# A change to a kernel

A Trainium2 kernel in raw Bass. Each change is traced through the code before it is run; then its result is given, and at the end why.

## The inputs

From the reference program:

~~~python
kernel_name = 'mk_seq_postln_d1_jaxref_r8_9871b7'
_drawn_inputs = setup_inputs
def setup_inputs(seed: int=0):
    np.random.seed(seed)
    _w = jnp.asarray
    def _L0_attn_setup():
        import jax, jax.numpy as jnp
        import numpy as np
        N_LAYER = 12
        N_HEAD = 16
        N_EMBD = 128
        key = jax.random.key(seed)
        k0, k1, k2 = jax.random.split(key, 3)
        B, T, C = (4, 256, N_EMBD)
        inputs_embeds = jax.random.normal(k0, (B, T, C), dtype=jnp.float32)
        Wqkv = jax.random.normal(k1, (N_LAYER, 3 * C, C), dtype=jnp.float32) * 0.0002
        bqkv = jnp.zeros((N_LAYER, 3 * C), dtype=jnp.float32)
        Wproj = jax.random.normal(k2, (N_LAYER, C, C), dtype=jnp.float32) * 0.0002
        bproj = jnp.zeros((N_LAYER, C), dtype=jnp.float32)
        return {'inputs_embeds': inputs_embeds, 'Wqkv': Wqkv, 'bqkv': bqkv, 'Wproj': Wproj, 'bproj': bproj}
    _L0_attn_in = _L0_attn_setup()
    def _L0_ffn_setup():
        import jax, jax.numpy as jnp
        import numpy as np
        DIM = 128
        HIDDEN = 384
        SCALE = 1.0 / 127.0
        def _dequant(w_int, dtype):
            return w_int.astype(dtype) * jnp.asarray(SCALE, dtype)
        key = jax.random.key(seed)
        k_x, k_g, k_u, k_d = jax.random.split(key, 4)
        x = jax.random.normal(k_x, (4, 256, DIM), dtype=jnp.float32)
        w_gate = jax.random.randint(k_g, (HIDDEN, DIM), -127, 128, dtype=jnp.int32)
        w_up = jax.random.randint(k_u, (HIDDEN, DIM), -127, 128, dtype=jnp.int32)
        w_down = jax.random.randint(k_d, (DIM, HIDDEN), -127, 128, dtype=jnp.int32)
        return {'x': x, 'w_gate': w_gate, 'w_up': w_up, 'w_down': w_down}
    _L0_ffn_in = _L0_ffn_setup()
    _d = {'L0_attn_inputs_embeds': _L0_attn_in['inputs_embeds'], 'L0_attn_Wqkv': _L0_attn_in['Wqkv'], 'L0_attn_bqkv': _L0_attn_in['bqkv'], 'L0_attn_Wproj': _L0_attn_in['Wproj'], 'L0_attn_bproj': _L0_attn_in['bproj'], 'L0_ffn_w_gate': _L0_ffn_in['w_gate'], 'L0_ffn_w_up': _L0_ffn_in['w_up'], 'L0_ffn_w_down': _L0_ffn_in['w_down']}
    _x0 = _d['L0_attn_inputs_embeds']
    _d['L0_attn_inputs_embeds'] = jax.random.normal(jax.random.fold_in(jax.random.key(seed), 1), (16, 256, 128), dtype=_x0.dtype)
    del _x0
    return _d
def setup_inputs(seed=0):
    import zlib
    import numpy as np
    out = dict(_drawn_inputs(seed))
    spreads = {'L0_attn_bqkv': (0.0, 0.8), 'L0_attn_bproj': (0.0, 0.1)}
    factors = {'L0_attn_Wqkv': 8.0, 'L0_attn_Wproj': 8.0}
    for name, (base, spread) in spreads.items():
        noise = np.random.default_rng([zlib.crc32(name.encode()), seed]).standard_normal(out[name].shape)
        drawn = base * np.exp(spread * noise) if base else spread * noise
        out[name] = jnp.asarray(drawn.astype(out[name].dtype))
    for name, factor in factors.items():
        out[name] = (out[name] * factor).astype(out[name].dtype)
    return out
~~~

## The kernel

This version passes the check below. Parts that the changes do not touch are left out, as marked.

~~~python
from contextlib import ExitStack
import numpy as np
import concourse.bass as bass
from concourse import mybir
F32 = mybir.dt.float32
F32R = mybir.dt.float32r
I32 = mybir.dt.int32
ALU = mybir.AluOpType
ACT = mybir.ActivationFunctionType
AX_X = mybir.AxisListType.X
P = 128
LAYERS = 12
BATCHES = 16
T = 256
HEADS = 16
HEAD = P // HEADS
QUAD = 32
QUADS = P // QUAD
ROWS = 3 * QUAD
GROUPS = 4
GB = BATCHES // GROUPS
PAIRS = BATCHES // 2
HIDDEN = 384
HC = HIDDEN // P
TILES = BATCHES * T // P
CT = 4
# ... lines 27 to 32 stand in the diff
BQ = (QUADS + 3) * P
BK, BV, BP = BQ + QUAD, BQ + 2 * QUAD, BQ + 3 * QUAD
WCOLS = BP + 1
C_ID, C_PROJ, C_BLK, C_HOT, C_OWN = 0, P, 2 * P, 2 * P + QUAD, 2 * P + QUAD + BATCHES
C_ONE = C_OWN + QUADS
CCOLS = C_ONE + 1
S_H, S_B, S_MU, SCOLS = 0, P, 2 * P, 2 * P + 2
def build(nc, x_tok, x_chan, weights, ffn_weights, consts, out):
    x_v = x_tok.rearrange("(t p) c -> p t c", p=P)
    out_v = out.rearrange("(n t p) c -> n p t c", p=P, t=CT)
    with ExitStack() as ctx:
        def sb(name, shape, dt=F32):
            return ctx.enter_context(nc.sbuf_tensor(name, shape, dt))
        def sem(name):
# ... lines 47 to 64 stand in the diff
        ident = cst[:, C_ID:C_ID + P]
        project = cst[:, C_PROJ:C_PROJ + P]
        blk = cst[:, C_BLK:C_BLK + QUAD]
        one_hot = cst[:, C_HOT:C_HOT + BATCHES]
        own_quad = cst[:, C_OWN:C_OWN + QUADS]
        xt = sb("xt", [P, TILES, P + 1])
        xchan = sb("xchan", [P, BATCHES * T])
        gram_raw = sb("gram_raw", [P, BATCHES, P + 1])
        gram = sb("gram", [P, BATCHES, P])
        state_hi = sb("state_hi", [P, BATCHES, SCOLS], F32R)
        state_lo = sb("state_lo", [P, BATCHES, SCOLS], F32R)
        state_hi_f = state_hi[:].bitcast(F32)
        state_lo_f = state_lo[:].bitcast(F32)
        step = sb("step", [P, BATCHES, P])
# ... lines 79 to 87 stand in the diff
        bqp = sb("bqp", [P, BATCHES, QUAD])
        mbq = sb("mbq", [P, BATCHES])
        rows = sb("rows", [P, 2 * QUAD])
        kdiag = sb("kdiag", [P, BATCHES, QUAD])
        vdiag = sb("vdiag", [P, QUADS, QUAD])
        shift = sb("shift", [P, BATCHES])
        mu_wide = sb("mu_wide", [P, 3 * BATCHES])
        mu = mu_wide[:, BATCHES:2 * BATCHES]
        mu_first, mu_second = mu_wide[:, BATCHES:3 * BATCHES], mu_wide[:, 0:2 * BATCHES]
        mu0 = sb("mu0", [P, BATCHES])
        neg_mu0 = sb("neg_mu0", [P, BATCHES])
# ... lines 99 to 106 stand in the diff
        wd = fw[:, 2 * HIDDEN:].rearrange("p (j c) -> p j c", j=HC)
        fw_int = sb("fw_int", [P, 3 * HIDDEN], I32)
        wd_mean = sb("wd_mean", [P, HC])
        low_most = sb("low_most", [P, 1])
        low_flag = sb("low_flag", [1, 1], I32)
        wp_mean = sb("wp_mean", [P, 1])
        wp_cent = sb("wp_cent", [P, P])
# ... lines 114 to 141 left out
        x_in = [sem(f"x_in{i}") for i in range(PAIRS)]
# ... lines 143 to 145 left out
        w_in = [sem("w_in0"), sem("w_in1")]
# ... lines 147 to 154 left out
        kdiag_ready = sem("kdiag_ready")
        centre_done = sem("centre_done")
        b_set = sem("b_set")
        ffn_chain = sem("ffn_chain")
        wd_summed = sem("wd_summed")
        wd_meaned = sem("wd_meaned")
# ... lines 161 to 167 stand in the diff
        mu_hi_set = sem("mu_hi_set")
        mu_split = sem("mu_split")
        mean_done = sem("mean_done")
        mean_full_ready = sem("mean_full_ready")
        mean_hi_ready = sem("mean_hi_ready")
        mean_rows_ready = sem("mean_rows_ready")
        mean_diag_ready = [sem(f"mean_diag_ready{g}") for g in range(GROUPS)]
# ... lines 175 to 177 left out
        m_done = sem("m_done")
        m_ready = sem("m_ready")
        bqp_ready = sem("bqp_ready")
# ... lines 181 to 191 stand in the diff
        step_lo_ready = sem("step_lo_ready")
        h_done = sem("h_done")
        h_hi_ready = sem("h_hi_ready")
# ... lines 195 to 197 left out
        b_lo_ready = sem("b_lo_ready")
        bsum_ready = sem("bsum_ready")
        wp_chain = sem("wp_chain")
        nu_part_ready = sem("nu_part_ready")
        nub_done = sem("nub_done")
        nub_ready = sem("nub_ready")
# ... lines 204 to 226 left out
        def group(tile, g):
            return tile[:, GB * g:GB * (g + 1), :]
        def loop(eng, count):
            return nc.Fori(0, count, engines=(eng.engine,), hint_back_edge=True)
        def every_layer(layer):
            for k in range(LAYERS):
                layer(k % 2, lambda per, count, k=k: per * k + count, k == LAYERS - 1, k == 0)
        def products(k):
# ... lines 235 to 240 stand in the diff
            return eng.tensor_tensor(
                mean_diag[:, GB * g:GB * (g + 1), :],
                mean_rows_f[:, 0:P].unsqueeze(1).to_broadcast([ROWS, GB, P]),
                one_hot[0:ROWS, GB * g:GB * (g + 1)].unsqueeze(2).to_broadcast([ROWS, GB, P]), ALU.mult)
        SECOND, THIRD = slice(QUAD, 2 * QUAD), slice(2 * QUAD, ROWS)
        halves = (slice(0, CT // 2), slice(CT // 2, CT))
# ... lines 247 to 249 left out
        def _(sp):
            per = TILES // PAIRS
            for i in range(0, PAIRS, 2):
                sp.dma_start(xt[:, per * i:per * (i + 1), 0:P], x_v[:, per * i:per * (i + 1), :]).then_inc(x_in[i], 16)
            for s in range(2):
# ... lines 255 to 263 stand in the diff
                sp.dma_start(out_v[bass.ds(c, 1), :, :, :].rearrange("a p t c -> (a p) t c"),
                             o[:, bass.ds(c * (CT * P), CT * P)].rearrange("p (t c) -> p t c", t=CT)).then_inc(out_done, 16)
            for h in range(2):
                sp.wait_ge(o_ready, CHUNKS + 1 + h)
                sp.dma_start(out_v[CHUNKS - 1][:, halves[h], :],
                             o[:, (CHUNKS - 1) * CT * P:].rearrange("p (t c) -> p t c", t=CT)[:, halves[h], :]).then_inc(out_done, 16)
            sp.wait_ge(out_done, 16 * (CHUNKS + 1))
        @block.gpsimd
        def _(pool):
# ... lines 273 to 275 left out
            nc.gpsimd.memset(state_lo_f[:, :, S_B:SCOLS], 0.0).then_inc(b_lo_ready, PAIRS)
            nc.gpsimd.memset(minus_half[:, :], -0.5).then_inc(o_ready, 1)
            def centre(c, slot):
                nc.gpsimd.tensor_tensor(
                    xc[:, slot, :].rearrange("p (b t) -> p b t", b=2),
# ... lines 281 to 290 stand in the diff
                    spread_means(nc.gpsimd, 3).then_inc(mean_diag_ready[3], 1)
                if last:
                    pool.wait_ge(b_lo_ready, at(PAIRS, PAIRS))
                    pool.wait_ge(kdiag_ready, at(2, 2))
                    for g in range(GROUPS):
                        nc.gpsimd.tensor_tensor(group(bsum, g), state_hi_f[:, GB * g:GB * (g + 1), S_B:S_B + P],
                                                state_lo_f[:, GB * g:GB * (g + 1), S_B:S_B + P],
                                                ALU.add).then_inc(bsum_ready, 1)
                    return
                for g in range(GROUPS):
                    pool.wait_ge(step_hi_ready, at(GROUPS, g + 1))
                    nc.gpsimd.tensor_tensor(group(step_lo, g), group(step, g), group(step_hi_f, g),
                                            ALU.subtract).then_inc(step_lo_ready, 1)
                if first:
                    pool.wait_ge(ffn_chain, 2)
                    nc.gpsimd.tensor_tensor(wgu_lo[:, :], fw[:, 0:2 * HIDDEN], wgu_hi[:, :].bitcast(F32),
                                            ALU.subtract).then_inc(ffn_w_ready, 1)
# ... lines 308 to 347 left out
        def _(act):
            per = TILES // PAIRS
            for i in range(1, PAIRS, 2):
                act.dma_start(xt[:, per * i:per * (i + 1), 0:P], x_v[:, per * i:per * (i + 1), :]).then_inc(x_in[i], 16)
                if i == 1:
                    act.dma_start(cst[:, :], consts).then_inc(cst_in, 16)
            act.dma_start(fw_int[:, :], ffn_weights).then_inc(fw_in, 16)
            act.wait_ge(warm_set, 1)
            nc.scalar.activation(silu_first[:, :], warm[:, 0:1], ACT.Silu)
            for pair in range(PAIRS):
                act.wait_ge(gram_done, pair + 1)
# ... lines 359 to 366 stand in the diff
                if first:
                    act.wait_ge(mean_rows_ready, 2)
# ... lines 369 to 377 stand in the diff
                    act.wait_ge(step_ready, at(GROUPS, g + 1))
                    nc.scalar.copy(group(step_hi, g), group(step, g)).then_inc(step_hi_ready, 1)
# ... lines 380 to 392 stand in the diff
                    two = pair_banks(e)
                    act.wait_ge(u_done, at(PAIRS, e + 1))
                    nc.scalar.copy(gram[:, 2 * e:2 * e + 2, :], ps[:, two, 0:P]).then_inc(gram_ready, 1)
                    nc.scalar.copy(state_hi[:, 2 * e:2 * e + 2, S_B:S_B + P], ps[:, two, P:2 * P]).then_inc(b_hi_ready, 1)
                    if first and e == 4:
                        act.wait_ge(fw_in, 16)
                        nc.scalar.copy(fw[:, 0:2 * HIDDEN], fw_int[:, 0:2 * HIDDEN]).then_inc(ffn_chain, 1)
                if first:
                    nc.scalar.mul(fw[:, 2 * HIDDEN:], fw_int[:, 2 * HIDDEN:], SCALE_W).then_inc(wd_scaled, 1)
                    act.wait_ge(ffn_chain, 1)
                    nc.scalar.copy(wgu_hi[:, :], fw[:, 0:2 * HIDDEN]).then_inc(ffn_chain, 1)
            every_layer(layer)
            def nub_copy(g):
                act.wait_ge(nub_done, g + 1)
                nc.scalar.copy(group(nu_b, g), products(NUB_BANKS[g])).then_inc(nub_ready, 1)
# ... lines 408 to 440 left out
        def _(dve):
# ... lines 442 to 456 left out
            def layer(s, at, last, first):
# ... lines 458 to 465 left out
                for h in range(2):
                    nc.vector.tensor_tensor(kdiag[:, n * h:n * (h + 1), :],
                                            rows[:, 0:QUAD].unsqueeze(1).to_broadcast([P, n, QUAD]),
                                            one_hot[:, n * h:n * (h + 1)].unsqueeze(2).to_broadcast([P, n, QUAD]),
                                            ALU.mult).then_inc(kdiag_ready, 1)
                if first:
                    dve.wait_ge(mean_rows_done, 1)
                    nc.vector.tensor_copy(mean_rows[:, 0:P], ps[0:ROWS, MEAN_BANK, 0:P]).then_inc(mean_hi_ready, 1)
                    nc.vector.tensor_copy(mean_full[SECOND, 0:P], ps[SECOND, MEAN_BANK, 0:P]).then_inc(mean_full_ready, 1)
                    nc.vector.tensor_scalar(mean_rows[:, P:2 * P], ps[0:ROWS, MEAN_BANK, 0:P], -1.0, None,
                                            ALU.mult).then_inc(mean_hi_ready, 1)
                    nc.vector.tensor_scalar(mean_full[THIRD, P:2 * P], ps[THIRD, MEAN_BANK, 0:P], -1.0, None,
                                            ALU.mult).then_inc(mean_full_ready, 1)
                    dve.wait_ge(mean_hi_ready, 2)
                    for r, cols, k in ((SECOND, slice(0, P), 1), (THIRD, slice(P, 2 * P), 2)):
                        dve.wait_ge(mean_full_ready, k)
                        nc.vector.tensor_tensor(mean_rows[r, cols], mean_full[r, cols], mean_rows_f[r, cols],
                                                ALU.subtract).then_inc(mean_rows_ready, 1)
                    dve.wait_ge(mean_rows_ready, 2)
                    for g in range(2):
                        spread_means(nc.vector, g).then_inc(mean_diag_ready[g], 1)
                if s == 1 and at(1, 0) == 1:
                    dve.wait_ge(wd_scaled, 1)
                    nc.vector.tensor_reduce(wd_mean[:, :], wd, AX_X, ALU.add).then_inc(wd_summed, 1)
                    dve.wait_ge(wd_summed, 1)
                    nc.vector.tensor_scalar(wd_mean[:, :], wd_mean[:, :], 1.0 / P, None, ALU.mult).then_inc(wd_meaned, 1)
# ... lines 492 to 498 stand in the diff
                if at(1, 0) == LAYERS - 2:
                    dve.wait_ge(w_in[1 - s], 16 * LAYERS // 2)
                    nc.vector.tensor_reduce(wp_mean[:, :], w[:, 1 - s, WP:WP + P], AX_X, ALU.add).then_inc(wp_chain, 1)
                    dve.wait_ge(wp_chain, 1)
                    nc.vector.tensor_scalar(wp_mean[:, :], wp_mean[:, :], 1.0 / P, None, ALU.mult).then_inc(wp_chain, 1)
                    dve.wait_ge(wp_chain, 2)
                    nc.vector.tensor_scalar(wp_cent[:, :], w[:, 1 - s, WP:WP + P], wp_mean[:, :], None,
                                            ALU.subtract).then_inc(wp_chain, 1)
                if not last:
                    nc.vector.tensor_copy(state_hi[:, :, S_MU], mu).then_inc(mu_hi_set, 1)
                    dve.wait_ge(mu_hi_set, at(1, 1))
                    nc.vector.tensor_tensor(state_lo[:, :, S_MU], mu, state_hi_f[:, :, S_MU],
                                            ALU.subtract).then_inc(mu_split, 1)
# ... lines 512 to 559 stand in the diff
                for g in range(GROUPS):
# ... lines 561 to 567 stand in the diff
                for e in range(PAIRS):
                    two = pair_banks(e)
                    dve.wait_ge(b_hi_ready, at(PAIRS, e + 1))
                    nc.vector.tensor_tensor(mu[:, 2 * e:2 * e + 2], ps[:, two, S_MU], shift[:, 2 * e:2 * e + 2],
                                            ALU.add).then_inc(mu_ready, 1)
                    nc.vector.tensor_tensor(state_lo[:, 2 * e:2 * e + 2, S_B:S_B + P], ps[:, two, P:2 * P],
# ... lines 574 to 581 stand in the diff
                dve.wait_ge(a_done, g + 1)
                nc.vector.tensor_tensor(group(a_cent, g), products(A_BANKS[g]),
                                        project.unsqueeze(1).to_broadcast([P, GB, P]), ALU.add).then_inc(a_ready, 1)
            a_part(0)
            a_part(1)
            def z_part(c, n, slot):
                dve.wait_ge(z_done, n + 1)
                nc.vector.tensor_tensor(
                    z[:, slot].rearrange("p (b t) c -> p b t c", b=2),
                    ps[:, Z_BANK, :].rearrange("p (b t c) -> p b t c", b=2, t=2),
                    nu_b[:, bass.ds(c * 2, 2), :].unsqueeze(2).to_broadcast([P, 2, 2, P]), ALU.add).then_inc(z_ready, 1)
            def var_part(n, tile, ready, y_first, square, var, var_ready, ve, ve_ready):
# ... lines 594 to 599 left out
                nc.vector.tensor_scalar(ve[:, :], var[:, :], 1.0 / P, EPS, ALU.mult, ALU.add).then_inc(ve_ready, 1)
# ... lines 601 to 664 left out
        def _(pe):
            def three_pass(dst, l_hi, l_lo, r_hi, r_lo):
                nc.tensor.matmul(dst, l_hi, r_hi, start=True, stop=False)
                nc.tensor.matmul(dst, l_hi, r_lo, start=False, stop=False)
                return nc.tensor.matmul(dst, l_lo, r_hi, start=False, stop=True)
# ... lines 670 to 675 left out
            for pair in range(PAIRS):
                pe.wait_ge(x_in[pair], 16)
                for k in range(2):
                    for part in range(2):
                        t = 2 * (2 * pair + k) + part
                        last = nc.tensor.matmul(ps[:, pair, k * (P + 1):(k + 1) * (P + 1)], xt[:, t, 0:P], xt[:, t, :],
                                                start=part == 0, stop=part == 1)
                last.then_inc(gram_done, 1)
            def centre_stage(g):
# ... lines 685 to 691 stand in the diff
            def layer(s, at, last_layer, first):
                def gk_stage(g, pairs=(0, 1)):
                    if first:
                        pe.wait_ge(gram_copied, max(2 * g + 2, GK_BANKS[g] + 1))
                    elif 0 in pairs:
                        pe.wait_ge(gram_ready, at(PAIRS, 2 * g + 2))
                    if g % 2 == 0:
                        pe.wait_ge(b_lo_ready, at(PAIRS, 5 + g))
                    for b in range(GB * g + 2 * pairs[0], GB * g + 2 * pairs[-1] + 2):
                        last = nc.tensor.matmul(one_product(GK_BANKS[g], b), gram_raw[:, b, 0:P] if first else gram[:, b, :],
                                                w[:, s, WK:WK + P], start=True, stop=True)
# ... lines 703 to 716 stand in the diff
                        for q in range(QUADS):
                            r = slice(QUAD * q, QUAD * (q + 1))
                            nc.tensor.matmul(ps[r, ROWS_BANK, 0:QUAD], mu_first, w[:, s, WK + QUAD * q:WK + QUAD * (q + 1)],
                                             start=True, stop=True)
                        for q in range(QUADS):
                            r = slice(QUAD * q, QUAD * (q + 1))
                            last = nc.tensor.matmul(ps[r, ROWS_BANK, QUAD:2 * QUAD], mu_second,
                                                    w[:, s, WV + QUAD * q:WV + QUAD * (q + 1)], start=True, stop=True)
                        last.then_inc(mean_done, 1)
                        pe.wait_ge(cst_in, 16)
                        pe.wait_ge(means_ready, 1)
                        nc.tensor.transpose(ps[0:ROWS, MEAN_BANK, 0:P], mean3[:, :, :].rearrange("p k b -> p (k b)"), ident)\
                            .then_inc(mean_rows_done, 1)
                        return
                    for q in range(QUADS):
                        r = slice(QUAD * q, QUAD * (q + 1))
                        last = nc.tensor.matmul(
# ... lines 734 to 755 stand in the diff
                rows_stage()
# ... lines 757 to 793 stand in the diff
                for e in range(PAIRS):
                    two = pair_banks(e)
# ... lines 796 to 802 stand in the diff
                    if e >= 4:
                        pe.wait_ge(b_lo_ready, at(PAIRS, PAIRS + e - 3))
                    for k in range(2):
                        b = 2 * e + k
                        last = three_pass(ps[:, two.start + k, 0:SCOLS], step_hi[:, b, :], step_lo[:, b, :],
                                          state_hi[:, b, :], state_lo[:, b, :])
                    last.then_inc(u_done, 1)
            every_layer(layer)
            def a_stage(g):
                pe.wait_ge(bsum_ready, g + 1)
                pe.wait_ge(step_ready, GROUPS * (LAYERS - 1) + g + 1)
                for b in range(GB * g, GB * (g + 1)):
                    last = nc.tensor.matmul(one_product(A_BANKS[g], b), bsum[:, b, :], step[:, b, :], start=True, stop=True)
                last.then_inc(a_done, 1)
            def nub_stage(g):
                for b in range(GB * g, GB * (g + 1)):
                    nc.tensor.matmul(one_product(NUB_BANKS[g], b), mu[:, b:b + 1].to_broadcast([P, P]), step[:, b, :],
                                     start=True, stop=False)
                    last = nc.tensor.matmul(one_product(NUB_BANKS[g], b), nu_part[:, b:b + 1].to_broadcast([P, P]), project,
                                            start=False, stop=True)
                last.then_inc(nub_done, 1)
            def z_stage(c, n, slot):
                pe.wait_ge(xc_ready, n + 1)
                for t in range(CT):
                    last = nc.tensor.matmul(
# ... lines 828 to 830 left out
            def ht_stage(n, slot):
                for t in range(CT):
                    pe.wait_ge(h1_ready, n * CT + (t + 1))
                    last = nc.tensor.transpose(ps[:, HT_BANK, P * t:P * (t + 1)], h1[:, slot, t, :], ident)
# ... lines 835 to 849 left out
            def down_stage(n, last_chunk=False):
                pe.wait_ge(y_ready, n + 1)
                for t in range(CT):
                    for j in range(HC):
# ... lines 854 to 856 left out
                        last = nc.tensor.matmul(ps[:, bank, P * t:P * (t + 1)], hid[:, j, P * t:P * (t + 1)],
                                                wd[:, j, :], start=j == 0, stop=j == HC - 1)
                    if last_chunk and t == CT // 2 - 1:
                        last.then_inc(down_done, 1)
                last.then_inc(down_done, 1)
# ... lines 862 to 881 stand in the diff
            pe.wait_ge(ffn_w_ready, 2)
            pe.wait_ge(nub_ready, 3)
            def chunk(c, slot, low, ahead=2):
                pe.wait_ge(ht_lo_ready, c + 1)
                for j in range(HC):
                    gate_stage(c, j, low)
# ... lines 888 to 893 left out
            def chunks(low):
                with loop(pe, CHUNKS // 2 - 1) as i:
                    for s in range(2):
                        chunk(i * 2 + s, s, low)
                chunk(CHUNKS - 2, 0, low, ahead=1)
                chunk(CHUNKS - 1, 1, low, ahead=0)
            pe.wait_ge(low_flag_ready, 1)
            flag = nc.values_load(low_flag[0:1, 0:1], engines=(pe.engine,), min_val=0, max_val=1)
# ... lines 902 to 904 left out
                chunks(False)
def lay_out(x, wqkv, bqkv, wproj, bproj, w_gate, w_up, w_down):
# ... lines 907 to 913 stand in the diff
    wts[:, :, BQ:BQ + QUAD] = 0
    for h in range(HEADS):
        rows, col = slice(HEAD * h, HEAD * (h + 1)), BQ + HEAD * (h % (QUAD // HEAD))
        wts[:, rows, col:col + HEAD] = bqkv[:, None, rows]
    wts[:, :, BK:BK + QUAD] = 0
    for q in range(QUADS):
        quad = slice(QUAD * q, QUAD * (q + 1))
        k_bias, v_bias = bqkv[:, None, P:2 * P][:, :, quad], bqkv[:, None, 2 * P:3 * P][:, :, quad]
        wts[1:, QUAD * q:QUAD * q + BATCHES, BK:BK + QUAD] = k_bias[1:]
        wts[:1, QUAD * q + BATCHES:QUAD * (q + 1), BK:BK + QUAD] = k_bias[:1]
# ... lines 924 to 926 left out
    cst = np.zeros((P, CCOLS), f)
# ... lines 928 to 958 left out
~~~

## The check

Each version is built for the chip and then run in the instruction-level simulator with its race detector on. The run must end, and the outputs must be finite and agree with the reference within bounds. A version can fail by a data race, a semaphore race, a deadlock, NaN or inf, wrong values, a read of memory that it has not written, or a refusal by the build. The simulator fills memory that was never written with NaN and refuses most reads of bytes that still belong to an earlier tile.

## Change 1, to the kernel above

~~~diff
--- before.py
+++ after.py
@@ -27,6 +27,7 @@
 CHUNKS = TILES // CT
 EPS = 1e-5
 WARM_START = 7
+LOW_LAYER = 2
 SCALE_ATT = float(np.float32(1.0) / np.sqrt(np.float32(HEAD)))
 SCALE_W = float(np.float32(1.0 / 127.0))
 WQ, WK, WV, WP = 0, QUADS * P, (QUADS + 1) * P, (QUADS + 2) * P
@@ -47,18 +48,17 @@
             return ctx.enter_context(nc.semaphore(name))
         ps = ctx.enter_context(nc.psum_tensor("ps", [P, 8, 512], F32))
         WARM_BANK = 7
-        CENTRE_BANKS = (2, 3, 4, 5)
-        MEAN_BANK = 7
-        GK_BANKS = (4, 5, 2, 3)
+        HALF_BANKS = (slice(0, 4), slice(4, 8))
+        CENTRE_BANKS = (2, 3, 6, 7)
+        MEAN_BANK = 4
+        GK_BANKS = (2, 3, 6, 7)
         ROWS_BANK = 0
-        M_BANKS = (1, 0)
-        S_BANKS = (6, 7, 4, 5)
-        STEP_BANKS = (2, 3, 6, 7)
-        SHIFT_BANK = 1
-        PAIR_BANKS = (slice(4, 6), slice(0, 2), slice(2, 4), slice(6, 8))
-        A_BANKS = (4, 5, 2, 3)
-        LOW_BANK = 0
-        NUB_BANKS = (0, 1, 7, 6)
+        M_BANKS = (1, 5)
+        H_BANKS = (0, 1, 4, 5)
+        SHIFT_BANK = 3
+        PAIR_BANKS = (slice(2, 4), slice(6, 8), slice(0, 2), slice(4, 6))
+        A_BANKS = (0, 1, 2, 3)
+        NUB_BANKS = (5, 6, 7, 6)
         Z_BANK, HT_BANK, DOWN_BANK = 4, 5, 6
         GATE_BANKS, UP_BANKS = (0, 2, 7), (1, 3, 0)
         cst = sb("cst", [P, CCOLS])
@@ -79,9 +79,7 @@
         step_hi = sb("step_hi", [P, BATCHES, P], F32R)
         step_lo = sb("step_lo", [P, BATCHES, P], F32R)
         step_hi_f = step_hi[:].bitcast(F32)
-        s_hi = sb("s_hi", [P, BATCHES, P], F32R)
-        s_lo = sb("s_lo", [P, BATCHES, P], F32R)
-        s_hi_f = s_hi[:].bitcast(F32)
+        s_rows = sb("s_rows", [P, 2, QUADS, 2 * P])
         gk = sb("gk", [P, BATCHES, P])
         mt = sb("mt", [P, BATCHES, QUAD])
         a_cent = sb("a_cent", [P, BATCHES, P])
@@ -99,8 +97,6 @@
         warm = sb("warm", [P, P])
         mean3 = sb("mean3", [P, 3, QUAD])
         w = sb("w", [P, 2, WCOLS])
-        wq_hi = sb("wq_hi", [P, QUADS, P], F32R)
-        wq_lo = sb("wq_lo", [P, QUADS, P], F32R)
         fw = sb("fw", [P, 3 * HIDDEN])
         wgu_hi = sb("wgu_hi", [P, 2 * HIDDEN], F32R)
         wgu_lo = sb("wgu_lo", [P, 2 * HIDDEN], F32R)
@@ -161,7 +157,6 @@
         ffn_w_ready = sem("ffn_w_ready")
         wd_scaled = sem("wd_scaled")
         low_most_ready = sem("low_most_ready")
-        low_total_done = sem("low_total_done")
         low_flag_ready = sem("low_flag_ready")
         gram_ready = sem("gram_ready")
         mu_ready = sem("mu_ready")
@@ -181,11 +176,9 @@
         mbq_ready = sem("mbq_ready")
         shift_done = sem("shift_done")
         shift_ready = sem("shift_ready")
-        wq_hi_set = sem("wq_hi_set")
-        wq_split = sem("wq_split")
         s_done = sem("s_done")
-        s_hi_ready = sem("s_hi_ready")
-        s_lo_ready = sem("s_lo_ready")
+        s_low_half_ready = sem("s_low_half_ready")
+        s_high_half_ready = sem("s_high_half_ready")
         n_done = sem("n_done")
         step_ready = sem("step_ready")
         step_hi_ready = sem("step_hi_ready")
@@ -235,6 +228,10 @@
             return ps[:, k, :].rearrange("p (b c) -> p b c", b=GB)
         def one_product(k, b):
             return ps[:, k, P * (b % GB):P * (b % GB + 1)]
+        def s_banks(h):
+            return ps[:, HALF_BANKS[h], 0:2 * P]
+        def n_banks(h):
+            return ps[:, HALF_BANKS[h], 2 * P:4 * P]
         def pair_banks(e):
             return PAIR_BANKS[e % len(PAIR_BANKS)]
         def spread_means(eng, g):
@@ -255,9 +252,8 @@
                 sp.dma_start(w[:, s, :], weights[s]).then_inc(w_in[s], 16)
             sp.dma_start(xchan[:, :], x_chan).then_inc(xchan_in, 16)
             for k in range(LAYERS - 2):
-                sp.wait_ge(s_done, k + 1)
+                sp.wait_ge(n_done, 2 * k + 2)
                 sp.wait_ge(shift_ready, k + 1)
-                sp.wait_ge(wq_split, k + 1)
                 sp.dma_start(w[:, k % 2, :], weights[k + 2]).then_inc(w_in[k % 2], 16)
             with loop(sp, CHUNKS - 1) as c:
                 sp.wait_ge(o_ready, c + 2)
@@ -281,10 +277,6 @@
                     xchan[:, bass.ds(c * (CT * P), CT * P)].rearrange("p (b t) -> p b t", b=2),
                     neg_mu0[:, bass.ds(c * 2, 2)].unsqueeze(2).to_broadcast([P, 2, T]), ALU.add).then_inc(xc_ready, 1)
             def layer(s, at, last, first):
-                pool.wait_ge(wq_hi_set, at(1, 1))
-                nc.gpsimd.tensor_tensor(wq_lo[:, :, :].rearrange("p r c -> p (r c)"), w[:, s, WQ:WQ + QUADS * P],
-                                        wq_hi[:, :, :].rearrange("p r c -> p (r c)").bitcast(F32),
-                                        ALU.subtract).then_inc(wq_split, 1)
                 if first:
                     pool.wait_ge(cst_in, 16)
                     pool.wait_ge(mean_rows_ready, 2)
@@ -359,8 +351,6 @@
                 nc.scalar.mul(gram_raw[:, 2 * pair:2 * pair + 2, :],
                               ps[:, pair, 0:2 * (P + 1)].rearrange("p (b c) -> p b c", b=2), 1.0 / T).then_inc(gram_copied, 1)
             def layer(s, at, last, first):
-                act.wait_ge(w_in[s], at(8, 16 - 8 * s))
-                nc.scalar.copy(wq_hi[:, :, :].rearrange("p r c -> p (r c)"), w[:, s, WQ:WQ + QUADS * P]).then_inc(wq_hi_set, 1)
                 for g in range(GROUPS):
                     act.wait_ge(gk_done, at(GROUPS, g + 1))
                     nc.scalar.copy(group(gk, g), products(GK_BANKS[g])).then_inc(gk_ready, 1)
@@ -369,9 +359,9 @@
                     for b in range(2 * GB, 3 * GB):
                         nc.scalar.activation(mean_diag[:, b, :], mean_rows_f[:, 0:P], ACT.Copy,
                                              scale=one_hot[0:ROWS, b:b + 1]).then_inc(mean_diag_ready[2], 1)
-                act.wait_ge(s_done, at(1, 1))
-                for g in range(GROUPS):
-                    nc.scalar.copy(group(s_hi, g), products(S_BANKS[g])).then_inc(s_hi_ready, 1)
+                for h in range(2):
+                    act.wait_ge(s_done, at(2, h + 1))
+                    nc.scalar.copy(s_rows[:, h, 0:2, :], s_banks(h)[:, 0:2, :]).then_inc(s_low_half_ready, 1)
                 if last:
                     return
                 def step_high(g):
@@ -380,13 +370,13 @@
                 def h_high(g):
                     act.wait_ge(h_done, at(GROUPS, g + 1))
                     nc.scalar.copy(state_hi[:, GB * g:GB * (g + 1), S_H:S_H + P],
-                                   products(STEP_BANKS[g])).then_inc(h_hi_ready, 1)
+                                   products(H_BANKS[g])).then_inc(h_hi_ready, 1)
                 step_high(0)
                 step_high(1)
+                step_high(2)
                 h_high(0)
-                step_high(2)
+                step_high(3)
                 h_high(1)
-                step_high(3)
                 h_high(2)
                 h_high(3)
                 for e in range(PAIRS):
@@ -492,7 +482,7 @@
                     dve.wait_ge(wd_meaned, 1)
                     nc.vector.tensor_tensor(wd, wd, wd_mean[:, :].unsqueeze(2).to_broadcast([P, HC, P]),
                                             ALU.subtract).then_inc(ffn_w_ready, 1)
-                if s == 0 and at(1, 0) == 2:
+                if at(1, 0) == LOW_LAYER:
                     dve.wait_ge(ffn_w_ready, 2)
                     nc.vector.tensor_reduce(low_most[:, :], wgu_lo[:].bitcast(F32), AX_X, ALU.max,
                                             apply_absolute_value=True).then_inc(low_most_ready, 1)
@@ -512,48 +502,48 @@
                 prod = [ps[:, M_BANKS[h], 0:n * QUAD].rearrange("p (b i) -> p b i", b=n) for h in range(2)]
                 def take_blocks(h):
                     dve.wait_ge(m_done, at(2, h + 1))
-                    nc.vector.tensor_tensor(mt[:, n * h:n * (h + 1), :], prod[h],
-                                            blk.unsqueeze(1).to_broadcast([P, n, QUAD]),
+                    nc.vector.tensor_tensor(mt[:, n * h:n * (h + 1), :].rearrange("p (j k) i -> p k j i", j=2),
+                                            prod[h].rearrange("p (k j) i -> p k j i", j=2),
+                                            blk.unsqueeze(1).unsqueeze(1).to_broadcast([P, QUADS, 2, QUAD]),
                                             ALU.mult).then_inc(m_ready, 1)
                 def centre_gram(g):
                     dve.wait_ge(centre_done, g + 1)
                     nc.vector.tensor_tensor(group(gram, g), gram_raw[:, GB * g:GB * (g + 1), 0:P], products(CENTRE_BANKS[g]),
                                             ALU.add).then_inc(gram_ready, 2)
-                def times_bq(h):
-                    nc.vector.tensor_tensor(bqp[:, n * h:n * (h + 1), :], prod[h],
-                                            w[:, s, BQ:BQ + QUAD].unsqueeze(1).to_broadcast([P, n, QUAD]),
-                                            ALU.mult).then_inc(bqp_ready, 1)
-                def low_of_s(g):
-                    dve.wait_ge(s_hi_ready, at(GROUPS, g + 1))
-                    nc.vector.tensor_tensor(group(s_lo, g), products(S_BANKS[g]), group(s_hi_f, g),
-                                            ALU.subtract).then_inc(s_lo_ready, 1)
+                def take_s(h):
+                    dve.wait_ge(s_done, at(2, h + 1))
+                    nc.vector.tensor_copy(s_rows[:, h, 2:4, :], s_banks(h)[:, 2:4, :]).then_inc(s_high_half_ready, 1)
                 def add_identity(g):
-                    dve.wait_ge(n_done, at(GROUPS, g + 1))
-                    nc.vector.tensor_tensor(group(step, g), products(STEP_BANKS[g]),
-                                            (project if last else ident).unsqueeze(1).to_broadcast([P, GB, P]),
+                    if g % 2 == 0:
+                        dve.wait_ge(n_done, at(2, g // 2 + 1))
+                    nc.vector.tensor_tensor(group(step, g).rearrange("p (k j) c -> p k j c", j=2),
+                                            n_banks(g // 2)[:, 2 * (g % 2):2 * (g % 2) + 2, :].rearrange("p k (j c) -> p k j c", j=2),
+                                            (project if last else ident).unsqueeze(1).unsqueeze(1).to_broadcast([P, 2, 2, P]),
                                             ALU.add).then_inc(step_ready, 1)
                 take_blocks(0)
                 take_blocks(1)
-                if first:
-                    centre_gram(0)
-                    centre_gram(1)
-                times_bq(0)
-                for g in range(GROUPS):
-                    low_of_s(g)
-                add_identity(0)
-                add_identity(1)
-                times_bq(1)
-                dve.wait_ge(bqp_ready, at(2, 2))
+                take_s(0)
+                take_s(1)
+                dve.wait_ge(m_ready, at(2, 2))
+                nc.vector.tensor_tensor(bqp[:, :, :], mt[:, :, :],
+                                        w[:, s, BQ:BQ + QUAD].unsqueeze(1).to_broadcast([P, BATCHES, QUAD]),
+                                        ALU.mult).then_inc(bqp_ready, 1)
+                dve.wait_ge(bqp_ready, at(1, 1))
                 nc.vector.tensor_reduce(mbq[:, :], bqp[:, :, :], AX_X, ALU.add).then_inc(mbq_ready, 1)
-                add_identity(2)
-                add_identity(3)
-                if first:
-                    centre_gram(2)
-                    centre_gram(3)
+                for h in range(2):
+                    add_identity(2 * h)
+                    add_identity(2 * h + 1)
+                    if first:
+                        centre_gram(2 * h)
+                        centre_gram(2 * h + 1)
                 def take_shift():
                     dve.wait_ge(shift_done, at(1, 1))
-                    nc.vector.tensor_scalar(shift[:, :], ps[:, SHIFT_BANK, 0:BATCHES], T * SCALE_ATT,
-                                            w[:, s, BP:BP + 1], ALU.mult, ALU.add).then_inc(shift_ready, 1)
+                    if at(1, 0) == LOW_LAYER:
+                        nc.vector.tensor_scalar(low_flag[:, :], ps[0:1, SHIFT_BANK, BATCHES:BATCHES + 1], 1.0, None,
+                                                ALU.min).then_inc(low_flag_ready, 1)
+                    nc.vector.tensor_scalar(shift[:, :].rearrange("p (h k j) -> p h k j", h=2, j=2),
+                                            ps[:, SHIFT_BANK, 0:BATCHES].rearrange("p (h j k) -> p h k j", h=2, j=2),
+                                            w[:, s, BP:BP + 1], None, ALU.add).then_inc(shift_ready, 1)
                 if last:
                     take_shift()
                     return
@@ -561,7 +551,7 @@
                     if g == 1:
                         take_shift()
                     dve.wait_ge(h_hi_ready, at(GROUPS, g + 1))
-                    nc.vector.tensor_tensor(state_lo[:, GB * g:GB * (g + 1), S_H:S_H + P], products(STEP_BANKS[g]),
+                    nc.vector.tensor_tensor(state_lo[:, GB * g:GB * (g + 1), S_H:S_H + P], products(H_BANKS[g]),
                                             state_hi_f[:, GB * g:GB * (g + 1), S_H:S_H + P],
                                             ALU.subtract).then_inc(h_lo_ready, 1)
                 dve.wait_ge(shift_ready, at(1, 1))
@@ -574,8 +564,6 @@
                                             state_hi_f[:, 2 * e:2 * e + 2, S_B:S_B + P],
                                             ALU.subtract).then_inc(b_lo_ready, 1)
             every_layer(layer)
-            dve.wait_ge(low_total_done, 1)
-            nc.vector.tensor_scalar(low_flag[:, :], ps[0:1, LOW_BANK, 0:1], 1.0, None, ALU.min).then_inc(low_flag_ready, 1)
             dve.wait_ge(shift_ready, LAYERS)
             nc.vector.tensor_tensor(nu_part[:, :], shift[:, :], mu0[:, :], ALU.add).then_inc(nu_part_ready, 1)
             def a_part(g):
@@ -685,7 +673,11 @@
                 pe.wait_ge(mean_diag_ready[g], GB if g == 2 else 1)
                 nc.tensor.matmul(ps[:, CENTRE_BANKS[g], :], mean_rows[:, P:2 * P], group(mean_diag, g), start=True, stop=True)\
                     .then_inc(centre_done, 1)
-            def shift_stage(s, n):
+            def shift_stage(s, n, low=False):
+                if low:
+                    pe.wait_ge(low_most_ready, 1)
+                    nc.tensor.matmul(ps[0:1, SHIFT_BANK, BATCHES:BATCHES + 1], low_most[:, :], cst[:, C_ONE:C_ONE + 1],
+                                     start=True, stop=True)
                 pe.wait_ge(mbq_ready, n)
                 nc.tensor.matmul(ps[:, SHIFT_BANK, 0:BATCHES], w[:, s, WP:WP + P], mbq[:, :], start=True, stop=True)\
                     .then_inc(shift_done, 1)
@@ -703,14 +695,15 @@
                     if 1 in pairs:
                         last.then_inc(gk_done, 1)
                 n = BATCHES // 2
+                def m_means(h):
+                    nc.tensor.matmul(ps[:, M_BANKS[h], 0:n * QUAD], vdiag[:, :, :].rearrange("p q c -> p (q c)"),
+                                     kdiag[:, n * h:n * (h + 1), :], start=True, stop=False)
                 def m_tokens(h):
                     for q in range(P // QUAD):
                         r = slice(QUAD * q, QUAD * (q + 1))
-                        nc.tensor.matmul(ps[r, M_BANKS[h], 0:n * QUAD], w[:, s, WV + QUAD * q:WV + QUAD * (q + 1)],
-                                         gk[:, n * h:n * (h + 1), r], start=True, stop=False)
-                def m_means(h):
-                    nc.tensor.matmul(ps[:, M_BANKS[h], 0:n * QUAD], vdiag[:, :, :].rearrange("p q c -> p (q c)"),
-                                     kdiag[:, n * h:n * (h + 1), :], start=False, stop=True).then_inc(m_done, 1)
+                        last = nc.tensor.matmul(ps[r, M_BANKS[h], 0:n * QUAD], w[:, s, WV + QUAD * q:WV + QUAD * (q + 1)],
+                                                gk[:, n * h:n * (h + 1), r], start=False, stop=True)
+                    last.then_inc(m_done, 1)
                 def rows_stage():
                     pe.wait_ge(mu_ready, at(PAIRS, PAIRS))
                     if first:
@@ -734,22 +727,26 @@
                             ps[r, ROWS_BANK, 0:2 * QUAD], mu_first,
                             w[:, s, WK:WK + 2 * P].rearrange("p (k c) -> p k c", k=2)[:, :, r], start=True, stop=True)
                     last.then_inc(mean_done, 1)
-                def s_stage():
-                    pe.wait_ge(b_lo_ready, at(PAIRS, PAIRS))
-                    if last_layer:
-                        pe.wait_ge(wp_chain, 3)
-                    if first:
-                        pe.wait_ge(mean_rows_ready, 2)
-                    pe.wait_ge(m_ready, at(2, 2))
-                    for k in range(GB):
-                        for g in range(GROUPS):
-                            for i in range(QUADS):
-                                r, at_quad = slice(QUAD * i, QUAD * (i + 1)), (i + g) % QUADS
-                                last = nc.tensor.matmul(
-                                    ps[QUAD * at_quad:QUAD * (at_quad + 1), S_BANKS[g], P * k:P * (k + 1)],
-                                    mt[r, GB * g + k, :], wp_cent[r, :] if last_layer else w[r, s, WP:WP + P],
-                                    start=True, stop=True)
+                def s_stage(h):
+                    pe.wait_ge(m_ready, at(2, h + 1))
+                    for j in range(2):
+                        for i in range(QUADS):
+                            r = slice(QUAD * i, QUAD * (i + 1))
+                            place = n * h + QUADS * j
+                            last = nc.tensor.matmul(s_banks(h)[:, i, P * j:P * (j + 1)],
+                                                    mt[r, place:place + QUADS, :].rearrange("p b i -> p (b i)"),
+                                                    wp_cent[r, :] if last_layer else w[r, s, WP:WP + P],
+                                                    start=True, stop=True)
                     last.then_inc(s_done, 1)
+                def n_stage(h):
+                    pe.wait_ge(s_low_half_ready, at(2, h + 1))
+                    pe.wait_ge(s_high_half_ready, at(2, h + 1))
+                    for i in range(QUADS):
+                        for k in range(QUADS):
+                            r = slice(QUAD * k, QUAD * (k + 1))
+                            last = nc.tensor.matmul(n_banks(h)[:, k, :], w[r, s, WQ + P * i:WQ + P * (i + 1)],
+                                                    s_rows[r, h, i, :], start=i == 0, stop=i == QUADS - 1)
+                    last.then_inc(n_done, 1)
                 pe.wait_ge(w_in[s], at(8, 16 - 8 * s))
                 gk_stage(0)
                 gk_stage(1, pairs=(0,))
@@ -757,37 +754,36 @@
                 gk_stage(1, pairs=(1,))
                 gk_stage(2)
                 gk_stage(3)
+                pe.wait_ge(b_lo_ready, at(PAIRS, PAIRS))
+                pe.wait_ge(kdiag_ready, at(2, 2))
+                m_means(0)
+                m_means(1)
                 pe.wait_ge(gk_ready, at(GROUPS, 2))
-                pe.wait_ge(kdiag_ready, at(2, 2))
                 m_tokens(0)
-                m_means(0)
                 pe.wait_ge(gk_ready, at(GROUPS, GROUPS))
                 m_tokens(1)
-                m_means(1)
+                if last_layer:
+                    pe.wait_ge(wp_chain, 3)
+                s_stage(0)
                 if first:
-                    centre_stage(0)
-                    centre_stage(1)
-                s_stage()
-                pe.wait_ge(wq_split, at(1, 1))
-                for g in range(GROUPS):
-                    if first:
-                        pe.wait_ge(gram_ready, min(2 * g + 2, GROUPS))
-                    pe.wait_ge(s_lo_ready, at(GROUPS, g + 1))
-                    three_pass(ps[:, STEP_BANKS[g], :], wq_hi[:, g, :], wq_lo[:, g, :], group(s_hi, g), group(s_lo, g))\
-                        .then_inc(n_done, 1)
+                    pe.wait_ge(mean_rows_ready, 2)
+                s_stage(1)
+                n_stage(0)
+                n_stage(1)
                 if last_layer:
                     return
-                if first:
-                    centre_stage(2)
-                    centre_stage(3)
                 for g in range(GROUPS):
                     if g == 2:
-                        shift_stage(s, at(1, 1))
+                        shift_stage(s, at(1, 1), at(1, 0) == LOW_LAYER)
+                    if first and g % 2 == 0:
+                        pe.wait_ge(step_ready, g + 2)
+                        centre_stage(g)
+                        centre_stage(g + 1)
                     if first:
                         pe.wait_ge(gram_ready, 2 * g + 2)
                     pe.wait_ge(step_ready, at(GROUPS, g + 1))
                     for b in range(GB * g, GB * (g + 1)):
-                        last = nc.tensor.matmul(one_product(STEP_BANKS[g], b), gram[:, b, :],
+                        last = nc.tensor.matmul(one_product(H_BANKS[g], b), gram[:, b, :],
                                                 step[:, b, :], start=True, stop=True)
                     last.then_inc(h_done, 1)
                 pe.wait_ge(mu_split, at(1, 1))
@@ -796,7 +792,7 @@
                     if e % 2 == 0:
                         pe.wait_ge(h_lo_ready, at(GROUPS, e // 2 + 1))
                         pe.wait_ge(step_lo_ready, at(GROUPS, e // 2 + 1))
-                    if e == 1:
+                    if e == 0:
                         pe.wait_ge(shift_ready, at(1, 1))
                     if e == 3:
                         pe.wait_ge(h_lo_ready, at(GROUPS, GROUPS))
@@ -862,20 +858,19 @@
             a_stage(0)
             a_stage(1)
             shift_stage(1, LAYERS)
-            pe.wait_ge(low_most_ready, 1)
-            nc.tensor.matmul(ps[0:1, LOW_BANK, 0:1], low_most[:, :], cst[:, C_ONE:C_ONE + 1],
-                             start=True, stop=True).then_inc(low_total_done, 1)
             a_stage(2)
             pe.wait_ge(nu_part_ready, 1)
             nub_stage(0)
             pe.wait_ge(a_ready, 1)
             z_stage(0, 0, 0)
+            pe.wait_ge(step_ready, GROUPS * LAYERS)
             nub_stage(1)
             pe.wait_ge(z_ready, 1)
             z_stage(1, 1, 1)
             a_stage(3)
             nub_stage(2)
             pe.wait_ge(a_ready, 2)
+            pe.wait_ge(nub_ready, 2)
             ht_stage(0, 0)
             nub_stage(3)
             pe.wait_ge(a_ready, GROUPS)
@@ -907,7 +902,7 @@
     f = np.float32
     wts = np.empty((LAYERS, P, WCOLS), f)
     for r in range(QUADS):
-        wts[:, :, WQ + P * r:WQ + P * (r + 1)] = np.roll(wqkv[:, 0:P], QUAD * r, axis=1)
+        wts[:, :, WQ + P * r:WQ + P * (r + 1)] = np.tile(wqkv[:, QUAD * r:QUAD * (r + 1)], (1, QUADS, 1))
     wts[:, :, WK:WK + P] = wqkv[:, P:2 * P].transpose(0, 2, 1)
     wts[:, :, WV:WV + P] = wqkv[:, 2 * P:3 * P].transpose(0, 2, 1)
     wts[:, :, WP:WP + P] = wproj.transpose(0, 2, 1)
~~~

### Trace

1. The hunks in order.
 - `LOW_LAYER = 2` is added.
 - Bank maps change: HALF (0-3, 4-7), CENTRE and GK (2,3,6,7), MEAN 4, M (1,5), H (0,1,4,5), SHIFT 3, PAIR (2-3, 6-7, 0-1, 4-5), A (0,1,2,3), NUB (5,6,7,6).
 - `s_rows` replaces `s_hi`/`s_lo`. `wq_hi`/`wq_lo` and their semaphores go. `s_low_half_ready` and `s_high_half_ready` arrive.
 - `s_banks` is columns 0:256 and `n_banks` columns 256:512 of four banks.
 - SP waits `n_done` and `shift_ready`. Pool and ACT lose the WQ split. ACT copies two S banks per half and reorders `step_high`.
 - DVE permutes `mt`, adds `take_s`, takes `bqp` from `mt`, reads N from `n_banks`, and moves `low_flag` and the shift permutation into `take_shift`.
 - PE issues means before tokens, splits S and N into halves, moves centring and the shift wait, and adds tail waits. WQ is tiled instead of rolled.

2. Batch order. `take_blocks` views the output as `(j k)` and the input as `(k j)`, j=2, so position 8h+4j+k holds batch 8h+2k+j. For h=1, j=1, k=2, position 14 holds batch 13. `s_stage` takes `place = n*h + QUADS*j` and four positions as 128 output rows, so partition 32k+x, bank i, column block j holds head quad i of batch 8h+2k+j. All of `s_rows` is written: banks 0:2 of a half by ACT, 2:4 by DVE.

3. N product. The tiled WQ puts wq row 32i+x at partition 32k+x of block i. `n_stage` multiplies `w[r, s, WQ + P*i...]` by `s_rows[r, h, i, :]` on the same partitions 32k and sums over i into bank k. Column block j is then batch 8h+2k+j. `add_identity(3)` reads h=1, k=2,3, giving batches 12..15, which is group 3. Shapes are [32,128] by [32,256] into 256 columns, within one bank.

4. Do two row tiles meet in one bank? In `s_stage` row tile i writes only bank i of the half. In `n_stage` row tile k writes only bank k. The Trainium skill's PSUM page makes different row tiles in one bank a collision, and the layout avoids it. With i outermost, the `start` at i=0 clears bank k's bits once; i=1..3 accumulate. The S values beside it are data, and only bits are cleared.

5. M accumulation. `m_means(h)` has `start=True` over 128 partitions and 256 columns of bank 1 or 5. The four `m_tokens` matmuls are `start=False` on the same 256 columns, one quadrant each, all bits set. Nothing else writes banks 1 and 5 in between. `m_done` rises on the last quadrant. The means wait for `kdiag_ready` and `b_lo_ready` at 8, so earlier pair reads of both banks are finished. The printed part of ACT's and Pool's layer bodies does not write `vdiag`; its write is in left-out DVE lines, and the old `m_means` also came behind `kdiag_ready`.

6. Shift. `mbq` is in position order; the `(h j k)` input and `(h k j)` output views undo it. `bqp` now uses masked `mt`. Is `T * SCALE_ATT` lost? The query weights and `bq` multiply the same M, and WQ and WP are plain in the printed lines, so the step can take its factor only from `blk`. Consistency between weight and bias then makes `blk` carry that factor. The `blk` constant is left out, so this is inferred. BQ has the same head blocks, so the mask drops nothing needed. The 3-free-dim views are of the same rank as those in `z_part`.

7. Layer opening. The last pairs use banks 2-3 (e=4), 6-7 (e=5), 0-1 (e=6), 4-5 (e=7). `gk_stage(0)` waits for 8k+5, so e=4 is read; `gk_stage(2)` waits for 8k+7, so e=5 and e=6 are read. Rows use bank 0 after `mu_ready` for e=7; that DVE increment follows e=6's `state_lo` in DVE order, with an extra instruction between the read and the awaited one avoided? In fact it directly follows. The Vector queue is strict FIFO, so the PSUM read is over. In layer 0 the gk waits are 3, 4, 7, 8 copies, and the means over every batch precede MEAN bank 4.

8. S and N banks. `s_stage(0)` writes 0-3: rows are read before `kdiag_ready`, M bank 1 before `m_ready` 1, gk banks 2,3 before `gk_ready` 4. `s_stage(1)` writes 4-7 after `m_ready` 2 and, in layer 0, `mean_rows_ready` 2, which follows every bank 4 read. ACT and DVE read different S banks. `n_stage(h)` waits for both half semaphores, whose totals are 2 per layer: 1, 2 first; 11, 12 in layer 5; 23, 24 last.

9. H, centre and shift. H0 in bank 0 needs `step_ready` 1, after banks 0,1 are read; H2 in bank 4 needs 3. In layer 0 centre 0,1 use banks 2,3 after `step_ready` 2; `gram_ready` 4 is seen at g=1 before the shift writes bank 3. Centre 2,3 use 6,7 after `step_ready` 4. DVE's matching order is add 0,1, centre 0,1, add 2,3, centre 2,3, and `mbq` precedes all of it. ACT's `step_high(2)` and `step_high(3)` need no H result. No cycle appears.

10. Update pairs. e=0 waits for `shift_ready` before banks 2-3. e=1 uses 6-7, released by `step_ready` 4 (in layer 0 by `gram_ready` 8). e=2 waits for `h_lo_ready` 2 for banks 0-1, e=3 for 4 for banks 4-5. e=4..7 wait for `b_lo_ready` 8k+9..8k+12, exactly the reads of e=0..3. The `gram_ready` increments by DVE end at 8 before ACT's begin.

11. Low flag. At layer 2 DVE produces `low_most` before any N work, after `ffn_w_ready` reaches 2 from layers 0 and 1. PE puts the total in bank 3 column 16, then the shift in columns 0:16; the second start leaves data intact. `shift_done` orders the read, and `low_flag_ready` rises once.

12. Weight reload. After `n_done` 2k+2 and `shift_ready` k+1, reads of WK, WV, WQ, WP, BQ and BP are over. BQ is read before `mbq_ready`, which precedes the shift. The deleted Pool and ACT reads were the only reason for SP's wait on `wq_split`. Reuse of `s_rows` is behind the next `s_done`, after the earlier N matmuls.

13. Tail. A0, A1 need `step_ready` 45, 46. Shift bank 3 is free at 46. NUB0 in bank 5 follows `nu_part_ready`, behind all four adds on DVE; NUB1 in bank 6 has an explicit 48. A3 in bank 3 follows the shift read through `nu_part_ready`. `nub_ready` 2 precedes HT in bank 5 and NUB3 in bank 6. Could that wait block? Only if ACT needs HT before `nub_copy(1)`; that order is in left-out lines. Gate and up banks 0-3 are covered by `a_ready` 4.

14. Weighing. No printed line gives a fault. The riskiest access is N sharing S's banks, closed by the two half-ready waits in `n_stage`. Open points are the scale in `blk`, ACT's hidden tail order, and any aliasing of `mean_diag`, whose declaration is left out. The correction of step 7 stands: e=6's read directly precedes the awaited increment. The forecast is a pass.

Verdict before the run: it passes the check (chance of passing: 80 in 100).

### Result

The version passed the check. It also gave the right result on a Trainium2 chip.

## Why change 1 passed

A near version failed with a data race:

~~~text
PsumBankConflict: PSUM bank conflict (core 0): PE WRITE(ps) and the earlier DVE READ(ps) both use PSUM bank 3, partitions 0-31, and nothing orders them: the earlier instruction is DVE instruction #117 and engine PE is only synchronized with DVE instructions through #116.
Prior Instruction I-1256 : DVE TensorScalarPtr out=[dt.int32@low_flag_set:[[1, 1], [1, 1]]] in=[dt.float32@ps_set+1552:[[4096, 1], [1, 1]], 1] op0=AluOpType.min reverse0=False op1=AluOpType.bypass reverse1=False apply_transpose=False is_tensor_scalar_addr=False is_scalar_tensor_tensor=False is_tensor_tensor_scan=False negate_second_output=False  update:S[low_flag_ready]++1
[cut]
~~~

From that version to this one:

~~~diff
--- before.py
+++ after.py
@@ -539,10 +539,10 @@
                 def take_shift():
                     dve.wait_ge(shift_done, at(1, 1))
+                    if at(1, 0) == LOW_LAYER:
+                        nc.vector.tensor_scalar(low_flag[:, :], ps[0:1, SHIFT_BANK, BATCHES:BATCHES + 1], 1.0, None,
+                                                ALU.min).then_inc(low_flag_ready, 1)
                     nc.vector.tensor_scalar(shift[:, :].rearrange("p (h k j) -> p h k j", h=2, j=2),
                                             ps[:, SHIFT_BANK, 0:BATCHES].rearrange("p (h j k) -> p h k j", h=2, j=2),
                                             w[:, s, BP:BP + 1], None, ALU.add).then_inc(shift_ready, 1)
-                    if at(1, 0) == LOW_LAYER:
-                        nc.vector.tensor_scalar(low_flag[:, :], ps[0:1, SHIFT_BANK, BATCHES:BATCHES + 1], 1.0, None,
-                                                ALU.min).then_inc(low_flag_ready, 1)
                 if last:
                     take_shift()
~~~

The most fragile place is bank 3 after the shift. At layer 2 DVE reads it twice: the shift from columns 0:16, and the flag from column 16. The next PE writes to bank 3 are pair e=0's, since `PAIR_BANKS[0]` is `slice(2, 4)`. Before them PE waits `shift_ready` under `if e == 0:`.

In the passing version `low_flag` is read first, and the op that increments `shift_ready` comes second. VectorE is strict FIFO by the Trainium skill's PSUM page, so this wait covers both reads.

The near version puts the flag read after the incrementing op. Its message names that read as DVE #117 and says PE is synchronized only through #116. The input `ps_set+1552` is 3*512 + 16, bank 3 column 16. No other wait printed between the shift and e=0's matmuls reaches #117: `h_lo_ready` at 1 does not, because group 0's low half is issued before `take_shift`, and `step_lo_ready` at 1 does not, because Pool's op waits only on the step chain, whose DVE adds come before `take_shift`. `low_flag_ready` is awaited by PE only in the tail. The message does not print the PE instruction; e=0's matmul is the likely one.

The deciding rule is that any two engines on one bank and quadrant need an order, whatever the columns. The message applies it and the PSUM page states it. This version ran correctly on the chip; the near version there is not run.

The trace in hindsight. The forecast was right. Step 10 decided it with "e=0 waits for `shift_ready` before banks 2-3". Step 11 closed the flag with "`shift_done` orders the read", which orders only the PE write before it; the release of bank 3 rests on the flag op standing ahead of the `shift_ready` op, which no step examined. Step 14 ranked N sharing S's banks as riskiest instead. Steps 5, 6, 7, 8 and 13 rested partly on left-out lines: `vdiag`, `blk`, `means_ready`, the rows read, ACT's tail. The pass settles the doubts on the `blk` factor, the tail order and `mean_diag` for this check.

To carry over. When a second read of a PSUM bank is added beside one whose semaphore releases that bank, check that the increment sits on the later of the two reads in that engine's order or on a compute op after it, or that another wait covers the later read, even if the columns differ.
